# A change to a kernel

A Trainium2 kernel in raw Bass. Each change is traced through the code before it is run; then its result is given, and at the end why.

## The inputs

From the reference program:

~~~python
kernel_name = 'mk_cond_resid_d4_seqx_r8_717b29'
~~~

The reference program's inputs, by name, type and shape:

~~~text
x: float32 [32, 32, 512]
itok_B_0_15: int32 [32]
itok_B_0_2: int32 [32]
itok_B_3_7: int32 [32]
itok_Bx16_0_63: int32 [32, 16]
itok_B_207_1644: int32 [32]
L0_cond_weights: float32 [16, 32, 32]
L1_cond_W: float32 [512, 512]
L1_cond_lora_A: float32 [5, 512, 32]
L1_cond_lora_B_w: float32 [512, 32]
L2_cond_weight: float32 [8, 512, 512]
L3_cond_Wq: float32 [4096, 512]
L3_cond_Wk: float32 [1024, 512]
L3_cond_Wv: float32 [1024, 512]
L3_cond_Wo: float32 [512, 4096]
L3_cond_q_norm_w: float32 [128]
L3_cond_k_norm_w: float32 [128]
L3_cond_k_cache: float32 [64, 32, 8, 128]
L3_cond_v_cache: float32 [64, 32, 8, 128]
~~~

## The kernel

This version passes the check below. Parts that the changes do not touch are left out, as marked.

~~~python
from contextlib import ExitStack
import concourse.bass as bass
import numpy as np
from concourse import mybir
F32 = mybir.dt.float32
F32R = mybir.dt.float32r
I32 = mybir.dt.int32
ALU = mybir.AluOpType
ACT = mybir.ActivationFunctionType
AX_X = mybir.AxisListType.X
P = 128
BANK = 512
B, S, H = 32, 32, 512
TOK = B * S
TT = TOK // P
BT = P // S
KC = H // P
# ... lines 18 to 21 left out
D, HQ, HK = 128, 32, 8
REP = HQ // HK
QW = REP * D
WE = QW + 2 * D
QK = QW + D
PAGES, PS, NPP = 64, 32, 16
L = NPP * PS
KEYS = L + S
NCH = L // P
PPT = P // PS
QS = REP * S
PG = NPP + 1
POOL_PAGES = 6
# ... lines 35 to 37 left out
HALF = D // 2
# ... lines 39 to 44 left out
def f32(ap):
    return ap.bitcast(F32)
class Bench:
    def __init__(self, nc, ctx, prefix):
        self.nc, self.ctx, self.prefix = nc, ctx, prefix
    def sb(self, name, shape, dt=F32):
        return self.ctx.enter_context(self.nc.sbuf_tensor(f"{self.prefix}_{name}", shape, dt))
    def psum(self, name, shape):
        return self.ctx.enter_context(self.nc.psum_tensor(f"{self.prefix}_{name}", shape, F32))
    def sem(self, name):
        return self.ctx.enter_context(self.nc.semaphore(f"{self.prefix}_{name}"))
def three_pass(pe, out, w_hi, w_lo, x_hi, x_lo, first, last):
    pe.matmul(out, w_lo, x_hi, start=first, stop=False)
    pe.matmul(out, w_hi, x_lo, start=False, stop=False)
    return pe.matmul(out, w_hi, x_hi, start=False, stop=last)
def stage_layers(nc, inp, ident, xT_hi, xT_lo, tabs, len_i, x, spare_a, spare_b, wn0, w_in, x3_d):
    with ExitStack() as ctx:
        m = Bench(nc, ctx, "lay")
        room = tabs[:].rearrange("p a t d -> p (a t d)")
# ... lines 64 to 86 left out
        inv = m.sb("inv", [P, HALF])
# ... lines 88 to 94 left out
        ps = [m.psum(f"ps{i}", [P, BANK]) for i in range(8)]
# ... lines 96 to 173 left out
        with nc.Block() as block:
            @block.sync
            def _(sp):
# ... lines 177 to 179 left out
                for i in range(2):
                    half = slice(i * TT // 2, (i + 1) * TT // 2)
# ... lines 182 to 202 left out
            def _(pool):
# ... lines 204 to 218 left out
                lo, hi = slice(0, HALF), slice(HALF, D)
                def table(i, half, values, weights):
# ... lines 221 to 228 left out
            def _(pe):
# ... lines 230 to 232 left out
                for n, u in enumerate(uses):
                    kind, i = u
                    bank = ps[n % 8]
# ... lines 236 to 284 left out
            def _(act):
# ... lines 286 to 292 left out
                for i, u in enumerate(uses):
                    bank, kind, j = ps[i % 8], *u
# ... lines 295 to 324 left out
            def _(dve):
# ... lines 326 to 375 left out
                for i, u in enumerate(uses):
                    bank, kind, j = ps[i % 8], *u
# ... lines 378 to 426 left out
def pages_of(nc, table, b, first, count, engine):
    return nc.values_load_multi_w_load_instructions(table[0:1, bass.ds(b * NPP + first, count)], engines=[engine],
                                                    min_val=0, max_val=PAGES - 1,
                                                    skip_runtime_bounds_check_because=IN_RANGE)[1]
# ... lines 431 to 437 left out
def load_value_page(eng, inp, tile, j, page, sem):
    v_pages = inp["L3_cond_v_cache"].rearrange("g s h d -> g s (h d)")
    r = slice(j % PPT * PS, (j % PPT + 1) * PS)
    eng.dma_start(tile[r, j // PPT, :], v_pages[bass.ds(page, 1)].rearrange("a s c -> (a s) c")).then_inc(sem, 16)
def load_head(eng, inp, c, tile, sem):
    src = inp["wqkv_t"][bass.ds(c, 1)].rearrange("a (k p) e -> p (a k) e", p=P)
    eng.dma_start(tile, src).then_inc(sem, 16)
def stage_project(nc, inp, ident, xT_hi, xT_lo, tabs, wn0, w_in0, table, q0, kT0, vc0, kq_in0, v_in0, q_d, k_d, v_d):
    with ExitStack() as ctx:
        m = Bench(nc, ctx, "prj")
        wn = [wn0, m.sb("wn1", [P, KC, WE])]
# ... lines 449 to 461 left out
        ps = [m.psum(f"ps{i}", [P, 2 * BANK]) for i in range(2)]
        pt = m.psum("pt", [P, 2 * BANK])
        w_in = [w_in0, m.sem("w_in1")]
# ... lines 465 to 473 left out
        normed = m.sem("normed")
        pool_step = m.sem("pool_step")
        turned = m.sem("turned")
# ... lines 477 to 481 left out
        UNROLL = 2 * TT
# ... lines 483 to 491 left out
        with nc.Block() as block:
            @block.sync
            def _(sp):
                sp.sem_inc(stage_free, 2)
                load_head(sp, inp, 1, wn[1][:], w_in[1])
                sp.dma_start(table[:], inp["itok_Bx16_0_63"].rearrange("(a b) j -> a (b j)", a=1)).then_inc(ids_in, 16)
                sp.wait_ge(ids_in, 16)
                def body(it, j, tail):
                    n, c, t, slot = it * UNROLL + j, it * 2 + j // TT, j % TT, j // TT
# ... lines 501 to 507 left out
                    sp.dma_start(q_d[tile, bass.ds(c, 1)].rearrange("b a d x -> d (b a) x"),
                                 qst[j % 2][:, :, 0:QS]).then_inc(stored, 16)
                    sp.dma_start(k_d[tile, :, bass.ds(c * S, S)].rearrange("b d x -> d b x"),
                                 qst[j % 2][:, :, QS:ST]).then_inc(stored, 16)
                    sp.wait_ge(v_staged, n + 1)
                    sp.dma_start(v_d[t, :, bass.ds(c * D, D)], vst[j % 4][:]).then_inc(stored, 16)
# ... lines 514 to 527 left out
            def _(pe):
                def multiply(j):
                    t, slot = j % TT, j // TT % 2
# ... lines 531 to 539 left out
                def body(it, j, tail):
                    n, c, t, slot = it * UNROLL + j, it * 2 + j // TT, j % TT, j // TT
                    if not (tail and j >= UNROLL - 2):
                        pe.wait_ge(roped, n + 1)
                        pe.wait_ge(v_staged, n + 1)
                        if t == TT - 2:
                            pe.wait_ge(w_lo_done, (c + 2) * KC)
                        multiply(j + 2)
                    pe.wait_ge(normed, n + 1)
                    pe.wait_ge(q_staged, n + 2)
                    for h in range(REP + 1):
                        o = pt[:, h * P:(h + 1) * P]
                        last = pe.transpose(o, qn[j % 2][:, h * P:(h + 1) * P], ident[:])
                    last.then_inc(turned, 1)
                loop(pe, body)
            @block.scalar
            def _(act):
                act.sem_inc(q_staged, 2)
                act.wait_ge(w_in[0], 16)
                for k in range(KC):
                    act.activation(wt_hi[0][:, k, :], wn[0][:, k, :], ACT.Copy).then_inc(w_hi_done, 1)
                def squares(j, n):
# ... lines 562 to 564 left out
                    act.activation(sq[j % 2][:, 0:QW], ps[j % 2][:, 0:QW], ACT.Square).then_inc(q_squared, 1)
                    act.wait_ge(k_roped, n + 1)
                    act.activation(sq[j % 2][:, QW:QK], ps[j % 2][:, QW:QK], ACT.Square).then_inc(squared, 1)
                    if not isinstance(n, int) or n >= 4:
                        act.wait_ge(stage_free, n - 1)
                    act.activation(vst[j % 4][:], ps[j % 2][:, QK:WE], ACT.Copy).then_inc(v_staged, 1)
                squares(0, 0)
                squares(1, 1)
                def body(it, j, tail):
                    n, c, t, slot = it * UNROLL + j, it * 2 + j // TT, j % TT, j // TT
                    if split_at(t, tail and slot == 1):
                        if t == 0:
                            act.wait_ge(w_in[1 - slot], (it + 1 + slot) * 16)
                        k = t // 2
                        act.activation(wt_hi[1 - slot][:, k, :], wn[1 - slot][:, k, :], ACT.Copy).then_inc(w_hi_done, 1)
                    if not (tail and j >= UNROLL - 2):
                        squares(j + 2, n + 2)
                    act.wait_ge(turned, n + 1)
# ... lines 583 to 586 left out
                    act.activation(qst[j % 2][:, :, QS:ST], k_src, ACT.Copy).then_inc(q_staged, 1)
                loop(act, body)
            @block.vector
            def _(dve):
                v = nc.vector
                def split_lo(k, slot, done):
                    dve.wait_ge(w_hi_done, done)
                    v.tensor_tensor(wt_lo[slot][:, k, :], wn[slot][:, k, :], f32(wt_hi[slot][:, k, :]),
                                    ALU.subtract).then_inc(w_lo_done, 1)
                for k in range(KC):
                    split_lo(k, 0, k + 1)
                def rope(j, n):
                    t, s = j % TT, j % 2
                    dve.wait_ge(mm_done, n + 1)
                    if not isinstance(n, int) or n >= 2:
                        dve.wait_ge(normed, n - 1)
# ... lines 603 to 605 left out
                    lo, hi = slice(0, HALF), slice(HALF, D)
# ... lines 607 to 609 left out
                    v.tensor_tensor(tb[s][:, QW + HALF:QK], k[:, lo], sn_k[:, t, hi], ALU.mult).then_inc(k_roped, 1)
# ... lines 611 to 613 left out
                    v.tensor_tensor(b[:, :, hi], q[:, :, lo], sn_q[:, t:t + 1, hi].broadcast_to([P, REP, HALF]), ALU.mult).then_inc(roped, 1)
# ... lines 615 to 618 left out
                def body(it, j, tail):
                    n, c, t, slot = it * UNROLL + j, it * 2 + j // TT, j % TT, j // TT
                    if split_at(t, tail and slot == 1):
                        k = t // 2
                        split_lo(k, 1 - slot, (c + 1) * KC + k + 1)
                    if not (tail and j >= UNROLL - 2):
                        rope(j + 2, n + 2)
                loop(dve, body)
            @block.gpsimd
            def _(pool):
                g = nc.gpsimd
                g.memset(power[:], -0.5)
                g.memset(floor[:], D * EPS).then_inc(pool_step, 1)
                pool.wait_ge(pool_step, 1)
                def body(it, j, tail):
                    n, s = it * UNROLL + j, j % 2
                    pool.wait_ge(roped, n + 1)
                    g.tensor_tensor(ta[s][:], ta[s][:], tb[s][:], ALU.add).then_inc(pool_step, 1)
                    pool.wait_ge(reduced, n + 1)
                    pool.wait_ge(q_staged, n + 1)
                    g.tensor_tensor(rs[s][:], ss[s][:], floor[:], ALU.add).then_inc(pool_step, 1)
                    pool.wait_ge(pool_step, n * 3 + 3)
                    g.tensor_tensor(rstd[s][:], rs[s][:], power[:], ALU.pow).then_inc(pool_step, 1)
                    pool.wait_ge(pool_step, n * 3 + 4)
                    r = rstd[s][:].rearrange("p (h a) -> p h a", a=1).broadcast_to([P, REP + 1, D])
                    rows = lambda x: x[s][:].rearrange("p (h d) -> p h d", h=REP + 1)
                    g.tensor_tensor(rows(qn), rows(ta), r, ALU.mult).then_inc(normed, 1)
                loop(pool, body)
SL = 8
# ... lines 648 to 654 stand in the diff
    SPLITS = 4
    EARLY = 7
    with ExitStack() as ctx:
        m = Bench(nc, ctx, "att")
        PA = (PG + 1) // 2
        KA, KB = PA * PS, (PG - PA) * PS
        PAD = 2 * KA
# ... lines 662 to 687 stand in the diff
        k_hi_done = m.sem("k_hi_done")
        q_hi_done = m.sem("q_hi_done")
        k_split = m.sem("k_split")
        q_split = m.sem("q_split")
        v_pool_in = [m.sem(f"v_pool_in{i}") for i in range(2)]
        numbered = m.sem("numbered")
        padded = m.sem("padded")
        masked = m.sem("masked")
        may_reduce = m.sem("may_reduce")
        scored = m.sem("scored")
# ... lines 698 to 717 stand in the diff
                load_value_page(eng, inp, vc[slot], j, pages[j], v_in[slot])
        with nc.Block() as block:
            @block.sync
# ... lines 721 to 728 stand in the diff
                    load_wo(sp, inp, i, wo[i], wo_in[i])
                def body(it, tail):
                    for slot in range(2):
                        b = it * 2 + slot
                        if not tail:
                            pages = pages_of(nc, table, b + 2, 0, NPP, mybir.EngineType.SP)
                            sp.wait_ge(q_split, (b + 1) * HK)
                            sp.wait_ge(k_split, (b + 1) * HK)
                            load_keys(sp, b + 2, slot, pages)
                            sp.wait_ge(valued, (b + 1) * HK)
                            load_values(sp, b + 2, slot, pages)
                        sp.wait_ge(o_staged, (b + 1) * (HK // GROUP) + 2)
                        sp.dma_start(o_d[bass.ds(b, 1)].rearrange("a d x -> (a d) x"),
                                     ost[slot][:].rearrange("p h x -> p (h x)")).then_inc(o_stored[slot], 16)
# ... lines 743 to 748 stand in the diff
            @block.gpsimd
            def _(pool):
                g = nc.gpsimd
                g.iota(key_no[:, 0:L], pattern=[[1, L]], base=0, channel_multiplier=0,
                       allow_small_or_imprecise_dtypes=True).then_inc(numbered, 1)
                g.memset(key_no[:, L:KEYS], -1.0).then_inc(numbered, 1)
                g.memset(key_no[:, KEYS:PAD], MASKED).then_inc(numbered, 1)
                pages0 = pages_of(nc, table, 0, NPP - POOL_PAGES, POOL_PAGES, mybir.EngineType.Pool)
                def load_first(pages):
                    for i in pages:
                        load_value_page(pool, inp, vc[0], NPP - POOL_PAGES + i, pages0[i], v_pool_in[0])
                def split(j, n):
                    pool.wait_ge(k_hi_done, n + 1)
                    g.tensor_tensor(k_lo[j % SPLITS][:], kT[j // HK % 2][:, :, j % HK, :], f32(k_hi[j % SPLITS][:]),
                                    ALU.subtract).then_inc(k_split, 1)
                def body(it, j, first, tail):
                    split(j, it * UNROLL + j)
                    i = (j % HK + 1) % HK
                    b = j // HK + (i < 1)
                    if i < POOL_PAGES and not (first and b < 1) and not (tail and b >= 2):
                        page, = pages_of(nc, table, it * 2 + b, NPP - POOL_PAGES + i, 1, mybir.EngineType.Pool)
                        if not (first and b < 2):
                            pool.wait_ge(valued, (it * 2 + b - 1) * HK)
                        load_value_page(pool, inp, vc[b % 2], NPP - POOL_PAGES + i, page, v_pool_in[b % 2])
                for j in range(UNROLL):
                    body(0, j, True, False)
                    if j in (1, 2):
                        load_first(range((j - 1) * POOL_PAGES // 2, j * POOL_PAGES // 2))
                with pool.Fori(1, B // 2 - 1) as it:
                    for j in range(UNROLL):
                        body(it, j, False, False)
                for j in range(UNROLL):
# ... lines 781 to 841 stand in the diff
                for j in range(UNROLL):
                    body(B // 2 - 1, j, True)
            @block.vector
            def _(dve):
                v = nc.vector
# ... lines 847 to 908 stand in the diff
                with dve.Fori(0, B // 2 - 1) as it:
                    for j in range(UNROLL):
                        body(it, j, False)
                for j in range(UNROLL):
                    body(B // 2 - 1, j, True)
# ... lines 914 to 929 stand in the diff
                    if j % HK == 0:
                        act.wait_ge(kq_in[j // HK % 2], (it + j // UNROLL + 1) * 16 * (PG + 1))
# ... lines 932 to 956 stand in the diff
                                       po[g % 2][:].rearrange("p (h q) -> p h q", h=GROUP), ACT.Copy).then_inc(o_staged, 1)
                with act.Fori(0, B // 2 - 1) as it:
                    for j in range(UNROLL):
# ... lines 960 to 966 stand in the diff
    UNROLL = 2 * Q
    CS = CH // SL
    WG = 2
    with ExitStack() as ctx:
        m = Bench(nc, ctx, "out")
        wt_hi = m.sb("wt_hi", [P, CH, H], F32R)
        wt_lo = m.sb("wt_lo", [P, CH, H], F32R)
# ... lines 974 to 984 stand in the diff
        unit_done = m.sem("unit_done")
        summed = m.sem("summed")
        stored = [m.sem(f"stored{i}") for i in range(2)]
        with nc.Block() as block:
            @block.sync
            def _(sp):
                def load_o(it, i):
# ... lines 992 to 997 stand in the diff
                load_o(0, 0)
                for s in range(2, SL):
                    sp.wait_ge(w_hi, (s - 1) * CS // WG)
                    sp.wait_ge(w_lo, (s - 1) * CS // WG)
                    load_wo(sp, inp, s, wn[s % 2], w_in[s % 2])
                    if s == 3:
                        load_o(0, 1)
                def store(t, s):
                    sp.wait_ge(summed, t + 1)
                    sp.dma_start(out_d[bass.ds(t, 1)].rearrange("a p h -> (a p) h"), y[s]).then_inc(stored[s], 16)
                def body(it, i, first, tail):
                    u = it * UNROLL + i
                    if not (tail and i + 2 >= UNROLL):
                        sp.wait_ge(o_lo_done, u + 1)
                        if (i + 2) % Q == 0 and not (first and i + 2 == Q):
                            sp.wait_ge(summed, it * 2 + (i + 2) // Q - 1)
                        load_o(it, i + 2)
                    if i % Q == 1 and not (first and i == 1):
                        store(it * 2 + i // Q - 1, (i // Q + 1) % 2)
# ... lines 1017 to 1027 left out
            def _(pe):
                def body(it, i, tail):
                    u, q = it * UNROLL + i, i % Q
                    pe.wait_ge(o_lo_done, u + 1)
                    if isinstance(it, int) and i < Q:
                        pe.wait_ge(w_lo, (q + 1) * CQ // WG)
                    if q == 0 and not (isinstance(it, int) and it == 0):
                        pe.wait_ge(summed, it * 2 + i // Q - 1)
                    for c in range(CQ):
                        w = q * CQ + c
                        last = three_pass(pe, py[i // Q][:], o_hi[i % 2][:, c, :], o_lo[i % 2][:, c, :], wt_hi[:, w, :],
                                          wt_lo[:, w, :], w == 0, w == CH - 1)
                    last.then_inc(unit_done, 1)
                for i in range(UNROLL):
                    body(0, i, False)
                with pe.Fori(1, TT // 2) as it:
                    for i in range(UNROLL):
                        body(it, i, False)
            @block.scalar
            def _(act):
                def split_w(q):
                    for c in range(q * CQ, (q + 1) * CQ, WG):
                        s = c // CS
                        act.wait_ge(w_in[s % 2], 16 * (s // 2 + 1))
# ... lines 1052 to 1058 stand in the diff
                    dst = o_hi[i % 2][:].rearrange("p c (b t) -> p c b t", b=BT)
                    act.activation(dst, src, ACT.Copy).then_inc(o_hi_done, 1)
                for i in range(UNROLL):
                    if i < Q:
# ... lines 1063 to 1068 stand in the diff
            def _(dve):
                v = nc.vector
                def split_w(q):
                    for c in range(q * CQ, (q + 1) * CQ, WG):
                        s = c // CS
                        dve.wait_ge(w_hi, c // WG + 1)
                        v.tensor_tensor(wt_lo[:, c:c + WG, :], wn[s % 2][:, c % CS:c % CS + WG, :],
                                        f32(wt_hi[:, c:c + WG, :]), ALU.subtract).then_inc(w_lo, 1)
# ... lines 1077 to 1082 left out
                def body(it, i, peeled):
                    u = it * UNROLL + i
                    dve.wait_ge(o_hi_done, u + 1)
                    src = o_n[i % 2][:].rearrange("p b (c t) -> p c b t", c=CQ)
                    dst = o_lo[i % 2][:].rearrange("p c (b t) -> p c b t", b=BT)
                    hi = f32(o_hi[i % 2][:]).rearrange("p c (b t) -> p c b t", b=BT)
                    v.tensor_tensor(dst, src, hi, ALU.subtract).then_inc(o_lo_done, 1)
                    if i == 1 and not peeled:
                        add(it * 2 - 1, 1, it - 1, isinstance(it, int))
                    if i == Q + 1:
                        add(it * 2, 0, it, peeled)
# ... lines 1094 to 1099 left out
                with dve.Fori(2, TT // 2) as it:
                    for i in range(UNROLL):
                        body(it, i, False)
                add(TT - 1, 1, TT // 2 - 1, False)
def program(nc, inp, out):
    x3_d = nc.dram_tensor("x3_scratch", [TT, P, H], F32).ap()
    q_d = nc.dram_tensor("q_scratch", [B, HK, D, QS], F32).ap()
# ... lines 1107 to 1112 stand in the diff
        room_a = m.sb("room_a", [P, PG * HK * PS])
        room_b = m.sb("room_b", [P, NCH * HK * D])
        x = room_a[:, 0:TT * H].rearrange("p (t h) -> p t h", t=TT)
        wn0 = room_b[:, 0:KC * WE].rearrange("p (k e) -> p k e", k=KC)
        kT0 = room_a[:].rearrange("p (j h t) -> p j h t", j=PG, h=HK)
        vc0 = room_b[:].rearrange("p (c x) -> p c x", c=NCH)
        q0 = m.sb("q0", [P, HK, QS])
        kq_in0, v_in0 = m.sem("kq_in0"), m.sem("v_in0")
        table = m.sb("table", [1, B * NPP], I32)
        len_i = m.sb("len_i", [P, B], I32)
        with ExitStack() as early:
            e = Bench(nc, early, "early")
            xT_hi = e.sb("xT_hi", [P, KC, TOK], F32R)
            xT_lo = e.sb("xT_lo", [P, KC, TOK], F32R)
            tabs = e.sb("tabs", [P, 4, TT, D])
            w_in = e.sem("w_in")
            stage_layers(nc, inp, ident, xT_hi, xT_lo, tabs, len_i, x, q0[:].rearrange("p h q -> p (h q)"), room_b[:, KC * WE:], wn0, w_in, x3_d)
            stage_project(nc, inp, ident, xT_hi, xT_lo, tabs, wn0, w_in, table, q0, kT0, vc0, kq_in0, v_in0, q_d, k_d, v_d)
# ... lines 1131 to 1138 stand in the diff
def inverse_frequencies():
    return (np.float32(1.0) / np.power(np.float32(THETA), np.arange(0, D, 2, dtype=np.float32) / np.float32(D))).astype(np.float32)
def laid_out(inputs):
    a = {n: np.asarray(inputs[n]) for n in INPUTS}
    heads = lambda n: a[n].reshape(HK, -1, H)
# ... lines 1144 to 1166 left out
~~~

## The check

Each version is built for the chip and then run in the instruction-level simulator with its race detector on. The run must end, and the outputs must be finite and agree with the reference within bounds. A version can fail by a data race, a semaphore race, a deadlock, NaN or inf, wrong values, a read of memory that it has not written, or a refusal by the build. The simulator fills memory that was never written with NaN and refuses most reads of bytes that still belong to an earlier tile.

## Change 1, to the kernel above

~~~diff
--- before.py
+++ after.py
@@ -648,7 +648,7 @@
 def load_wo(eng, inp, s, tile, sem):
     w = HQ * D // SL
     eng.dma_start(tile[:], inp["wo_t"][s * w:(s + 1) * w].rearrange("(c p) o -> p c o", p=P)).then_inc(sem, 16)
-def stage_attend(nc, inp, ident, table, len_i, wo, wo_in, q0, kT0, vc0, kq_in0, v_in0, q_d, k_d, v_d, o_d):
+def stage_attend(nc, inp, ident, table, len_i, wo, wo_in, q0, kT0, vc0, kq_in0, v_in0, q_d, k_d, v_d, o_d, inv_d):
     GROUP = 4
     UNROLL = 2 * HK
     AHEAD = 4
@@ -662,26 +662,27 @@
         kT = [kT0, m.sb("kT1", [P, PG, HK, PS])]
         k_hi = [m.sb(f"k_hi{i}", [P, PG, PS], F32R) for i in range(SPLITS)]
         k_lo = [m.sb(f"k_lo{i}", [P, PG, PS], F32R) for i in range(SPLITS)]
-        q_hi = [m.sb(f"q_hi{i}", [P, QS], F32R) for i in range(SPLITS)]
-        q_lo = [m.sb(f"q_lo{i}", [P, QS], F32R) for i in range(SPLITS)]
+        q_hi = [m.sb(f"q_hi{i}", [P, GROUP, QS], F32R) for i in range(2)]
+        q_lo = [m.sb(f"q_lo{i}", [P, GROUP, QS], F32R) for i in range(2)]
         vc = [vc0, m.sb("vc1", [P, NCH, HK * D])]
         q = [q0, m.sb("q1", [P, HK, QS])]
-        vn = [m.sb(f"vn{i}", [S, HK * D]) for i in range(2)]
+        vz = [m.sb(f"vz{i}", [P, HK // GROUP, GROUP, D]) for i in range(2)]
         lens = m.sb("lens", [P, B])
         key_no = m.sb("key_no", [P, PAD])
         mask = [m.sb(f"mask{i}", [P, PAD]) for i in range(2)]
         neg = [m.sb(f"neg{i}", [P, PAD]) for i in range(2)]
         nmax = [m.sb(f"nmax{i}", [P, 1]) for i in range(2)]
-        prob = [m.sb(f"prob{i}", [P, KEYS]) for i in range(2)]
-        total = [m.sb(f"total{i}", [P, 1]) for i in range(2)]
-        inv = [m.sb(f"inv{i}", [P, 1]) for i in range(2)]
-        pT = [m.sb(f"pT{i}", [P, NCH + 1, P]) for i in range(2)]
+        prob = [m.sb(f"prob{i}", [P, GROUP, KEYS]) for i in range(2)]
+        pn = [m.sb(f"pn{i}", [P, GROUP, S]) for i in range(2)]
+        total = [m.sb(f"total{i}", [P, HK]) for i in range(2)]
+        inv = m.sb("inv", [P, B * HK])
+        invT = m.sb("invT", [P, 2, P])
+        pT = [m.sb(f"pT{i}", [P, NCH, P]) for i in range(2)]
+        pnT = [m.sb(f"pnT{i}", [P, P]) for i in range(2)]
         ost = [m.sb(f"ost{i}", [P, HK, P]) for i in range(2)]
         ps = [m.psum(f"ps{i}", [P, 2, BANK]) for i in range(2)]
-        pa = m.psum("pa", [P, BANK])
-        pb = m.psum("pb", [P, BANK])
+        pt = [m.psum(f"pt{i}", [P, BANK]) for i in range(2)]
         po = [m.psum(f"po{i}", [P, BANK]) for i in range(2)]
-        NA = 2
         lens_ready = m.sem("lens_ready")
         kq_in = [kq_in0, m.sem("kq_in1")]
         v_in = [v_in0, m.sem("v_in1")]
@@ -698,20 +699,31 @@
         maxed = m.sem("maxed")
         exped = m.sem("exped")
         inverted = m.sem("inverted")
-        normed = m.sem("normed")
-        turned_a = m.sem("turned_a")
-        turned_b = m.sem("turned_b")
-        out_a = m.sem("out_a")
-        out_b = m.sem("out_b")
+        turned = m.sem("turned")
+        new_turned = m.sem("new_turned")
+        inv_turned = m.sem("inv_turned")
+        kept = m.sem("kept")
+        new_kept = m.sem("new_kept")
+        inv_kept = m.sem("inv_kept")
+        inv_stored = m.sem("inv_stored")
+        zeroed = m.sem("zeroed")
+        gathered = m.sem("gathered")
         valued = m.sem("valued")
         o_staged = m.sem("o_staged")
         o_stored = [m.sem(f"o_stored{i}") for i in range(2)]
+        INV_AT = (GROUP - 1, UNROLL - 1)
+        def bank_of(j):
+            return (j // GROUP * (GROUP + 1) + j % GROUP) % 2
+        def new_bank_of(j):
+            return (j // GROUP * (GROUP + 1) + GROUP) % 2
         def load_keys(eng, b, slot, pages):
             load_new_keys(eng, q_d, k_d, b, q[slot], kT[slot], kq_in[slot])
             for j, page in enumerate(pages):
                 load_key_page(eng, inp, kT[slot], j, page, kq_in[slot])
         def load_new_values(eng, b, slot):
-            eng.dma_start(vn[slot][:], v_d[bass.ds(b, 1)].rearrange("a s c -> (a s) c")).then_inc(v_in[slot], 16)
+            for i in range(GROUP):
+                src = v_d[bass.ds(b, 1)].rearrange("a s (g h d) -> (a s) g h d", g=HK // GROUP, h=GROUP)
+                eng.dma_start(vz[slot][i * S:(i + 1) * S, :, i, :], src[:, :, i, :]).then_inc(v_in[slot], 16)
         def load_values(eng, b, slot, pages):
             load_new_values(eng, b, slot)
             for j in range(NPP - POOL_PAGES):
@@ -721,8 +733,9 @@
             def _(sp):
                 for slot in range(2):
                     sp.sem_inc(o_stored[slot], 16)
+                pages = pages_of(nc, table, 1, 0, NPP, mybir.EngineType.SP)
+                sp.wait_ge(zeroed, 2)
                 load_new_values(sp, 0, 0)
-                pages = pages_of(nc, table, 1, 0, NPP, mybir.EngineType.SP)
                 load_keys(sp, 1, 1, pages)
                 load_values(sp, 1, 1, pages)
                 for i in range(2):
@@ -743,6 +756,10 @@
                 with sp.Fori(0, B // 2 - 1) as it:
                     body(it, False)
                 body(B // 2 - 1, True)
+                for half in range(2):
+                    sp.wait_ge(inv_kept, half + 1)
+                    sp.dma_start(inv_d[half * P:(half + 1) * P, :], invT[:, half, :]).then_inc(inv_stored, 16)
+                sp.wait_ge(inv_stored, 32)
                 for slot in range(2):
                     sp.wait_ge(o_stored[slot], (B // 2 + 1) * 16)
                     sp.wait_ge(wo_in[slot], 16)
@@ -781,61 +798,78 @@
                     body(B // 2 - 1, j, False, True)
             @block.tensor
             def _(pe):
-                def scores(j, n):
+                def scores(j, n, group):
                     i, x = j % 2, j % SPLITS
-                    pe.wait_ge(q_split, n + 1)
+                    qh, ql = (a[j // GROUP % 2][:, j % GROUP, :] for a in (q_hi, q_lo))
+                    if j % GROUP == 0:
+                        pe.wait_ge(q_split, (group + 1) * GROUP)
                     pe.wait_ge(k_split, n + 1)
-                    three_pass(pe, ps[i][:, 0, 0:KA], q_hi[x][:], q_lo[x][:], k_hi[x][:, 0:PA, :], k_lo[x][:, 0:PA, :], True, True)
-                    three_pass(pe, ps[i][:, 1, 0:KB], q_hi[x][:], q_lo[x][:], k_hi[x][:, PA:PG, :], k_lo[x][:, PA:PG, :],
+                    three_pass(pe, ps[i][:, 0, 0:KA], qh, ql, k_hi[x][:, 0:PA, :], k_lo[x][:, 0:PA, :], True, True)
+                    three_pass(pe, ps[i][:, 1, 0:KB], qh, ql, k_hi[x][:, PA:PG, :], k_lo[x][:, PA:PG, :],
                                True, True).then_inc(scored, 1)
-                def turn(j):
-                    p = prob[j % 2]
-                    for c in range(NA, NCH):
-                        pe.transpose(pb[:, (c - NA) * P:(c - NA + 1) * P], p[:, c * P:(c + 1) * P], ident[:])
-                    pe.transpose(pb[0:S, (NCH - NA) * P:(NCH - NA + 1) * P], p[:, L:KEYS], ident[:]).then_inc(turned_b, 1)
-                    for c in range(NA):
-                        t = pe.transpose(pa[:, c * P:(c + 1) * P], p[:, c * P:(c + 1) * P], ident[:])
-                    t.then_inc(turned_a, 1)
+                def turn(j, bank):
+                    p = prob[j // GROUP % 2][:, j % GROUP, :]
+                    for c in range(NCH):
+                        t = pe.transpose(bank[:, c * P:(c + 1) * P], p[:, c * P:(c + 1) * P], ident[:])
+                    t.then_inc(turned, 1)
+                def turn_new(j, group, bank):
+                    pe.wait_ge(gathered, group + 1)
+                    pe.transpose(bank[:, 0:P], pn[j // GROUP % 2][:].rearrange("p h t -> p (h t)"), ident[:]).then_inc(new_turned, 1)
+                def turn_inv(half, bank):
+                    pe.wait_ge(inverted, (half + 1) * B // 2)
+                    pe.transpose(bank[:, P:2 * P], inv[:, half * P:(half + 1) * P], ident[:]).then_inc(inv_turned, 1)
                 def values(j, n):
                     s, h = j // HK % 2, j % HK
                     cols = slice(h * D, (h + 1) * D)
                     o = po[j // GROUP % 2][:, j % GROUP * P:(j % GROUP + 1) * P]
-                    pe.wait_ge(out_b, n + 1)
-                    for c in range(NA, NCH):
-                        pe.matmul(o, vc[s][:, c, cols], pT[j % 2][:, c, :], start=(c == NA), stop=False)
-                    pe.matmul(o, vn[s][:, cols], pT[j % 2][0:S, NCH, :], start=False, stop=False)
-                    pe.wait_ge(out_a, n + 1)
-                    for c in range(NA):
-                        t = pe.matmul(o, vc[s][:, c, cols], pT[j % 2][:, c, :], start=False, stop=(c == NA - 1))
-                    t.then_inc(valued, 1)
+                    pe.wait_ge(kept, n + 1)
+                    for c in range(NCH):
+                        pe.matmul(o, vc[s][:, c, cols], pT[j % 2][:, c, :], start=(c == 0 and j % GROUP == 0), stop=False)
+                def new_values(j, group):
+                    s, g = j // HK % 2, j // GROUP % 2
+                    pe.wait_ge(new_kept, group + 1)
+                    for h in range(GROUP):
+                        t = pe.matmul(po[g][:, h * P:(h + 1) * P], vz[s][:, g, h, :], pnT[g][:], start=False, stop=(h == GROUP - 1))
+                    t.then_inc(valued, GROUP)
                 pe.wait_ge(padded, 2)
-                scores(0, 0)
-                scores(1, 1)
+                scores(0, 0, 0)
+                scores(1, 1, 0)
                 for i in range(2):
                     pe.wait_ge(maxed, i + 1)
-                    scores(i + 2, i + 2)
-                    pe.wait_ge(normed, i + 1)
-                    if i:
-                        pe.wait_ge(out_a, i)
-                        pe.wait_ge(out_b, i)
-                    turn(i)
+                    scores(i + 2, i + 2, 0)
+                    pe.wait_ge(exped, i + 1)
+                    turn(i, pt[bank_of(i)])
                 def body(it, j, tail):
                     n = it * UNROLL + j
                     b = it * 2 + j // HK
+                    group = it * (UNROLL // GROUP) + j // GROUP
+                    late = tail and j + 2 >= UNROLL
                     if j % GROUP == 0:
-                        pe.wait_ge(o_staged, it * (UNROLL // GROUP) + j // GROUP + 1)
+                        pe.wait_ge(o_staged, group + 1)
                     if j % HK == 0:
-                        pe.wait_ge(v_in[j // HK], (it + 1) * (PG - POOL_PAGES) * 16)
+                        pe.wait_ge(v_in[j // HK], (it + 1) * (NPP - POOL_PAGES + GROUP) * 16)
                         pe.wait_ge(v_pool_in[j // HK], (it + 1) * POOL_PAGES * 16)
                     values(j, n)
                     if not (tail and j + AHEAD >= UNROLL):
                         pe.wait_ge(maxed, n + 3)
-                        scores(j + AHEAD, n + AHEAD)
-                    if not (tail and j + 2 >= UNROLL):
-                        pe.wait_ge(normed, n + 3)
-                        pe.wait_ge(out_a, n + 2)
-                        pe.wait_ge(out_b, n + 2)
-                        turn(j + 2)
+                        scores(j + AHEAD, n + AHEAD, group + 1)
+                    if j % GROUP == GROUP - 2:
+                        pe.wait_ge(kept, n + 1)
+                        turn_new(j, group, pt[new_bank_of(j)])
+                        if tail and j + 1 in INV_AT:
+                            turn_inv(INV_AT.index(j + 1), pt[new_bank_of(j)])
+                    if j % GROUP == GROUP - 1:
+                        new_values(j, group)
+                    if not late:
+                        x = j + 2
+                        pe.wait_ge(exped, n + 3)
+                        if x % GROUP == 0:
+                            pe.wait_ge(kept, n + 2)
+                        elif x % GROUP == 1:
+                            pe.wait_ge(new_kept, group + 1)
+                        else:
+                            pe.wait_ge(kept, n + 1)
+                        turn(x, pt[bank_of(x)])
                 with pe.Fori(0, B // 2 - 1) as it:
                     for j in range(UNROLL):
                         body(it, j, False)
@@ -847,62 +881,75 @@
                 for i in range(2):
                     v.memset(ps[i][:, 1, KB:KA], 0.0).then_inc(padded, 1)
                 v.tensor_copy(lens[:], len_i[:]).then_inc(lens_ready, 1)
+                for slot in range(2):
+                    v.memset(vz[slot][:], 0.0).then_inc(zeroed, 1)
                 def smallest(j):
                     halves = [a.rearrange("p (a k) -> p a k", a=2) for a in (neg[j % 2][:], mask[j // HK % 2][:])]
                     v.tensor_tensor_reduce(halves[0], halves[1], ps[j % 2][:, :, 0:KA], 1.0, 3.0e38,
                                            ALU.add, ALU.min, nmax[j % 2][:]).then_inc(maxed, 1)
                 def make_mask(b, slot):
                     v.tensor_scalar(mask[slot][:], key_no[:], lens[:, bass.ds(b, 1)], MASKED, ALU.is_ge, ALU.mult).then_inc(masked, 1)
-                def split_q(j, n, it):
-                    if not isinstance(n, int) or n >= SPLITS:
-                        dve.wait_ge(scored, n - SPLITS + 1)
-                    if j % HK == 0:
-                        dve.wait_ge(kq_in[j // HK % 2], (it + j // UNROLL + 1) * 16 * (PG + 1))
-                    src = q[j // HK % 2][:, j % HK, :]
-                    v.tensor_copy(q_hi[j % SPLITS][:], src).then_inc(q_hi_done, 1)
-                    dve.wait_ge(q_hi_done, n + 1)
-                    v.tensor_tensor(q_lo[j % SPLITS][:], src, f32(q_hi[j % SPLITS][:]), ALU.subtract).then_inc(q_split, 1)
+                def q_part(g, it):
+                    s, h = g * GROUP // HK % 2, g * GROUP % HK
+                    return q[s][:, h:h + GROUP, :], q_hi[g % 2], q_lo[g % 2]
+                def split_q_hi(g, it, group):
+                    if not isinstance(group, int) or group >= 2:
+                        dve.wait_ge(scored, (group - 1) * GROUP)
+                    if g * GROUP % HK == 0:
+                        dve.wait_ge(kq_in[g * GROUP // HK % 2], (it + g * GROUP // UNROLL + 1) * 16 * (PG + 1))
+                    src, hi, lo = q_part(g, it)
+                    v.tensor_copy(hi[:], src).then_inc(q_hi_done, 1)
+                def split_q_lo(g, it, group):
+                    dve.wait_ge(q_hi_done, group + 1)
+                    src, hi, lo = q_part(g, it)
+                    v.tensor_tensor(lo[:], src, f32(hi[:]), ALU.subtract).then_inc(q_split, GROUP)
                 def minimum(j, n, b):
                     dve.wait_ge(scored, n + 1)
+                    if not isinstance(n, int) or n >= 2:
+                        dve.wait_ge(exped, n - 1)
                     if j % HK == 0:
                         dve.wait_ge(masked, b + 1)
                     dve.sem_inc(may_reduce, 1)
                     smallest(j)
-                def normalize(j, n):
+                def gather(j, n):
                     dve.wait_ge(exped, n + 1)
-                    v.reciprocal(inv[j % 2][:], total[j % 2][:]).then_inc(inverted, 1)
-                    dve.wait_ge(inverted, n + 1)
-                    v.tensor_scalar(prob[j % 2][:], prob[j % 2][:], inv[j % 2][:, 0:1], None, ALU.mult).then_inc(normed, 1)
+                    v.tensor_copy(pn[j // GROUP % 2][:], prob[j // GROUP % 2][:, :, L:KEYS]).then_inc(gathered, 1)
+                def invert(j, n, b):
+                    s = j // HK % 2
+                    dve.wait_ge(exped, n + 1)
+                    v.reciprocal(inv[:, bass.ds(b * HK, HK)], total[s][:]).then_inc(inverted, 1)
                 def keep(j, n):
-                    dve.wait_ge(turned_a, n + 1)
-                    v.tensor_copy(pT[j % 2][:, 0:NA, :], pa[:, 0:NA * P].rearrange("p (c q) -> p c q", c=NA)).then_inc(out_a, 1)
-                split_q(0, 0, 0)
-                split_q(1, 1, 0)
+                    dve.wait_ge(turned, n + 1)
+                    v.tensor_copy(pT[j % 2][:], pt[bank_of(j)][:].rearrange("p (c q) -> p c q", c=NCH)).then_inc(kept, 1)
+                split_q_hi(0, 0, 0)
+                split_q_lo(0, 0, 0)
                 dve.wait_ge(padded, 2)
                 dve.wait_ge(numbered, 3)
                 dve.wait_ge(lens_ready, 1)
                 make_mask(0, 0)
                 minimum(0, 0, 0)
-                split_q(2, 2, 0)
-                split_q(3, 3, 0)
+                split_q_hi(1, 0, 1)
+                split_q_lo(1, 0, 1)
                 minimum(1, 1, 0)
                 make_mask(1, 1)
-                normalize(0, 0)
                 keep(0, 0)
                 minimum(2, 2, 0)
-                normalize(1, 1)
-                for i in range(SPLITS, EARLY):
-                    split_q(i, i, 0)
                 def body(it, j, tail):
-                    n = it * UNROLL + j
+                    n, g = it * UNROLL + j, j // GROUP + 2
+                    group = it * (UNROLL // GROUP) + g
                     if not (tail and j + 3 >= UNROLL):
                         minimum(j + 3, n + 3, it * 2 + (j + 3) // HK)
                     if not (tail and j + 1 >= UNROLL):
                         keep(j + 1, n + 1)
-                    if not (tail and j + 2 >= UNROLL):
-                        normalize(j + 2, n + 2)
-                    if not (tail and j + EARLY >= UNROLL):
-                        split_q(j + EARLY, n + EARLY, it)
+                    if not (tail and g >= UNROLL // GROUP):
+                        if j % GROUP == 0:
+                            split_q_hi(g, it, group)
+                        if j % GROUP == 2:
+                            split_q_lo(g, it, group)
+                    if j % GROUP == 1:
+                        gather(j + 2, n + 2)
+                    if j % HK == HK - 3:
+                        invert(j + 2, n + 2, it * 2 + j // HK)
                     if not tail and j % HK == HK - 4:
                         dve.wait_ge(maxed, n + 4)
                         make_mask(it * 2 + 2 + j // HK, j // HK)
@@ -914,16 +961,21 @@
             @block.scalar
             def _(act):
                 act.sem_inc(o_staged, 2)
-                def exps(j, n):
-                    if not isinstance(n, int) or n >= 2:
-                        act.wait_ge(turned_a, n - 1)
+                def exps(j, n, b, group):
+                    s, h = j // HK % 2, j % HK
+                    if j % GROUP == 0 and (not isinstance(group, int) or group >= 2):
+                        act.wait_ge(new_turned, group - 1)
+                    if h == 0 and (not isinstance(b, int) or b >= 2):
+                        act.wait_ge(inverted, b - 1)
                     act.wait_ge(maxed, n + 1)
-                    act.activation(prob[j % 2][:], neg[j % 2][:, 0:KEYS], ACT.Exp, bias=nmax[j % 2][:, 0:1], scale=-1.0,
-                                   accum_out=total[j % 2][:]).then_inc(exped, 1)
-                def keep(j, n):
-                    act.wait_ge(turned_b, n + 1)
-                    act.activation(pT[j % 2][:, NA:NCH, :], pb[:, 0:(NCH - NA) * P].rearrange("p (c q) -> p c q", q=P), ACT.Copy)
-                    act.activation(pT[j % 2][0:S, NCH, :], pb[0:S, (NCH - NA) * P:(NCH - NA + 1) * P], ACT.Copy).then_inc(out_b, 1)
+                    act.activation(prob[j // GROUP % 2][:, j % GROUP, :], neg[j % 2][:, 0:KEYS], ACT.Exp, bias=nmax[j % 2][:, 0:1], scale=-1.0,
+                                   accum_out=total[s][:, h:h + 1]).then_inc(exped, 1)
+                def keep_new(j, group):
+                    act.wait_ge(new_turned, group + 1)
+                    act.activation(pnT[j // GROUP % 2][:], pt[new_bank_of(j)][:, 0:P], ACT.Copy).then_inc(new_kept, 1)
+                def keep_inv(half, j):
+                    act.wait_ge(inv_turned, half + 1)
+                    act.activation(invT[:, half, :], pt[new_bank_of(j)][:, P:2 * P], ACT.Copy).then_inc(inv_kept, 1)
                 def split_k(j, n, it):
                     if not isinstance(n, int) or n >= SPLITS:
                         act.wait_ge(scored, n - SPLITS + 1)
@@ -932,25 +984,27 @@
                     act.activation(k_hi[j % SPLITS][:], kT[j // HK % 2][:, :, j % HK, :], ACT.Copy).then_inc(k_hi_done, 1)
                 split_k(0, 0, 0)
                 split_k(1, 1, 0)
-                exps(0, 0)
+                exps(0, 0, 0, 0)
                 split_k(2, 2, 0)
                 split_k(3, 3, 0)
-                exps(1, 1)
-                keep(0, 0)
-                exps(2, 2)
+                exps(1, 1, 0, 0)
+                exps(2, 2, 0, 0)
                 for i in range(SPLITS, EARLY):
                     split_k(i, i, 0)
                 def body(it, j, tail):
                     n = it * UNROLL + j
-                    if not (tail and j + 1 >= UNROLL):
-                        keep(j + 1, n + 1)
+                    group = it * (UNROLL // GROUP) + j // GROUP
+                    if j % GROUP == GROUP - 1:
+                        if tail and j in INV_AT:
+                            keep_inv(INV_AT.index(j), j)
+                        keep_new(j, group)
                     if not (tail and j + 3 >= UNROLL):
-                        exps(j + 3, n + 3)
+                        exps(j + 3, n + 3, it * 2 + (j + 3) // HK, group + (j % GROUP + 3) // GROUP)
                     if not (tail and j + EARLY >= UNROLL):
                         split_k(j + EARLY, n + EARLY, it)
                     if j % GROUP == GROUP - 1:
                         g = j // GROUP
-                        act.wait_ge(valued, n + 1)
+                        act.wait_ge(valued, (group + 1) * GROUP)
                         if g % 2 == 0:
                             act.wait_ge(o_stored[j // HK], (it + 1) * 16)
                         act.activation(ost[j // HK][:, g % 2 * GROUP:(g % 2 + 1) * GROUP, :],
@@ -960,7 +1014,7 @@
                         body(it, j, False)
                 for j in range(UNROLL):
                     body(B // 2 - 1, j, True)
-def stage_output(nc, inp, ident, wn, w_in, room, o_d, x3_d, out_d):
+def stage_output(nc, inp, ident, wn, w_in, room, room_b, o_d, inv_d, x3_d, out_d):
     CH = HQ * D // P
     Q = 4
     CQ = CH // Q
@@ -974,11 +1028,14 @@
         o_n = [m.sb(f"o_n{i}", [P, BT, CQ * S]) for i in range(2)]
         o_hi = [m.sb(f"o_hi{i}", [P, CQ, P], F32R) for i in range(2)]
         o_lo = [m.sb(f"o_lo{i}", [P, CQ, P], F32R) for i in range(2)]
+        inv = [room_b[:, i * BT * CQ * S:(i + 1) * BT * CQ * S].rearrange("p (b x) -> p b x", b=BT) for i in range(2)]
         x3, y = ([room[:, (2 * a + i) * H:(2 * a + i + 1) * H] for i in range(2)] for a in range(2))
         py = [m.psum(f"py{i}", [P, BANK]) for i in range(2)]
         w_hi = m.sem("w_hi")
         w_lo = m.sem("w_lo")
         o_in = [m.sem(f"o_in{i}") for i in range(2)]
+        inv_in = [m.sem(f"inv_in{i}") for i in range(2)]
+        o_scaled = m.sem("o_scaled")
         x3_in = [m.sem(f"x3_in{i}") for i in range(2)]
         o_hi_done = m.sem("o_hi_done")
         o_lo_done = m.sem("o_lo_done")
@@ -992,6 +1049,8 @@
                     t, q, s = it * 2 + i // Q, i % Q, i % 2
                     src = o_d[bass.ds(t * BT, BT), :, q * CQ * S:(q + 1) * CQ * S].rearrange("b d x -> d b x")
                     sp.dma_start(o_n[s][:], src).then_inc(o_in[s], 16)
+                    scale = inv_d[bass.ds(t * BT, BT), q * CQ * S:(q + 1) * CQ * S]
+                    sp.dma_start(inv[s], scale.partition_broadcast(P)).then_inc(inv_in[s], 16)
                     if q == 0:
                         x = x3_d[bass.ds(t, 1)].rearrange("a p h -> (a p) h")
                         sp.dma_start(x3[i // Q % 2], x).then_inc(x3_in[i // Q % 2], 16)
@@ -1052,7 +1111,7 @@
                         act.activation(wt_hi[:, c:c + WG, :], wn[s % 2][:, c % CS:c % CS + WG, :], ACT.Copy).then_inc(w_hi, 1)
                 def body(it, i):
                     u = it * UNROLL + i
-                    act.wait_ge(o_in[i % 2], (it * (UNROLL // 2) + i // 2 + 1) * 16)
+                    act.wait_ge(o_scaled, u + 1)
                     if not isinstance(u, int) or u >= 2:
                         act.wait_ge(unit_done, u - 1)
                     src = o_n[i % 2][:].rearrange("p b (c t) -> p c b t", c=CQ)
@@ -1063,6 +1122,17 @@
                         split_w(i)
                     body(0, i)
                 with act.Fori(1, TT // 2) as it:
+                    for i in range(UNROLL):
+                        body(it, i)
+            @block.gpsimd
+            def _(pool):
+                g = nc.gpsimd
+                def body(it, i):
+                    u, s = it * UNROLL + i, i % 2
+                    pool.wait_ge(o_in[s], (it * (UNROLL // 2) + i // 2 + 1) * 16)
+                    pool.wait_ge(inv_in[s], (it * (UNROLL // 2) + i // 2 + 1) * 16)
+                    g.tensor_tensor(o_n[s][:], o_n[s][:], inv[s], ALU.mult).then_inc(o_scaled, 1)
+                with pool.Fori(0, TT // 2) as it:
                     for i in range(UNROLL):
                         body(it, i)
             @block.vector
@@ -1107,6 +1177,7 @@
     k_d = nc.dram_tensor("k_scratch", [B, D, HK * S], F32).ap()
     v_d = nc.dram_tensor("v_scratch", [TT, P, HK * D], F32).ap()
     o_d = nc.dram_tensor("o_scratch", [B, D, HK * P], F32).ap()
+    inv_d = nc.dram_tensor("inv_scratch", [B * HK, P], F32).ap()
     with ExitStack() as ctx:
         m = Bench(nc, ctx, "all")
         ident = m.sb("ident", [P, P])
@@ -1131,8 +1202,8 @@
         wo = [m.sb(f"wo{i}", [P, HQ // SL, H]) for i in range(2)]
         wo_in = [m.sem(f"wo_in{i}") for i in range(2)]
         v_rows = v_d.rearrange("t (b s) c -> (t b) s c", s=S)
-        stage_attend(nc, inp, ident, table, len_i, wo, wo_in, q0, kT0, vc0, kq_in0, v_in0, q_d, k_d, v_rows, o_d)
-        stage_output(nc, inp, ident, wo, wo_in, room_a, o_d, x3_d, out.rearrange("(t b) s h -> t (b s) h", b=BT))
+        stage_attend(nc, inp, ident, table, len_i, wo, wo_in, q0, kT0, vc0, kq_in0, v_in0, q_d, k_d, v_rows, o_d, inv_d)
+        stage_output(nc, inp, ident, wo, wo_in, room_a, room_b, o_d, inv_d.rearrange("(b h) q -> b (h q)", b=B), x3_d, out.rearrange("(t b) s h -> t (b s) h", b=BT))
 INPUTS = ["x", "itok_B_0_15", "itok_B_0_2", "itok_B_3_7", "itok_Bx16_0_63", "itok_B_207_1644", "L0_cond_weights",
           "L1_cond_W", "L1_cond_lora_A", "L1_cond_lora_B_w", "L2_cond_weight", "L3_cond_Wq", "L3_cond_Wk", "L3_cond_Wv",
           "L3_cond_Wo", "L3_cond_q_norm_w", "L3_cond_k_norm_w", "L3_cond_k_cache", "L3_cond_v_cache"]
~~~

### Trace

1. Hunks in order.
- `stage_attend` gains `inv_d`.
- Buffers: `q_hi`/`q_lo` become two group tiles. `vn` becomes `vz` [128,2,4,128]. `prob` holds four heads. `pn`, `pnT`, `invT` are new, and `inv` grows to [128,256]. `pa`/`pb` become `pt[0..1]`.
- Semaphores: `normed`, `turned_a/b` and `out_a/b` go. `turned`, `new_turned`, `inv_turned`, `kept`, `new_kept`, `inv_kept`, `inv_stored`, `zeroed`, `gathered` arrive.
- SP: four diagonal `vz` DMAs, the `zeroed` wait, the `inv_d` stores.
- PE, DVE, ACT bodies are rewritten around groups of four heads.
- Output stage: `inv` in `room_b`, a Pool multiply, `o_scaled`.

2. Space. PSUM: `ps` 4 banks, `pt` 2, `po` 2, total 8. SBUF in attend: outer tiles 17408+16384+4096+2048+128+512+16384 = 56960 bytes. Attend tiles, with `prob` at 17408, come to about 117200. The sum of about 174200 is far below roughly 208 KiB.

3. Does the `pt` rotation overwrite unread data? PE order is turn 0,1,2,3,new0,4,5,6,7,new1,8. `bank_of` gives 0,1,0,1, new 0, then 1,0,1,0, new 1, then 0. It alternates, and 20 uses per trip keep parity, so x=16 lands on 20%2=0.
- turn(2), body n=0: `kept` 1, releasing turn 0.
- turn(3): `kept` 2.
- new0 at j=2: `kept` 3, releasing turn 2 in bank 0.
- turn(4) at j=2: `kept` n+2 = 4, releasing turn 3.
- turn(5) at j=3: `new_kept` 1, releasing new0.
- turn(6): `kept` 5.

Each wait names the bank's previous reader, so no PE write meets a DVE or ACT read in one bank.

4. `turn_inv` writes columns 128:256 of the bank holding new0. Could ACT read that bank meanwhile? In the tail ACT does `keep_inv`, waiting `inv_turned`, before `keep_new`; it reads nothing there earlier. turn(5)'s `new_kept` wait follows both ACT reads, since the ACT queue is FIFO. At j=14 nothing follows. `inverted` 16 and 32 match one increment per batch; b=31 is inverted in DVE body 13.

5. `po` accumulation: `start=(c == 0 and j % GROUP == 0)` clears the bank's bits only at head 0. The Trainium skill's PSUM page says a matmul without the first flag overwrites where the bit is clear and adds where set, and allows groups on disjoint columns with one first flag. Heads 1-3 therefore overwrite at c=0 and then add. `new_values` adds with all bits set. No other start hits the bank before group+2, which waits `o_staged` group+1; the initial 2 makes group 2 wait for one real staging.

6. New-key arithmetic. `pn` [q,h,t] is transposed to `pnT` rows h*32+t. `vz[:, g, h, :]` is nonzero only in rows h*32..h*32+31, so the product picks head h. Who zeroes the rest? DVE memsets both tiles, `sp.wait_ge(zeroed, 2)` precedes the first DMA, and later DMAs rewrite only the diagonal. The order reaches PE through `v_in`. Count: 10 pages + 4 = 14, equal to `NPP - POOL_PAGES + GROUP`. The slot-0 page loads sit in left-out project lines; the old count, 11 with one new-value DMA, implies 10.

7. Reuse of group tiles.
- `prob`: exps of group g waits `new_turned` g-1, so turn_new(g-2) is complete. PE had already turned that group, and `gathered` covered the DVE read.
- `pn`: gather(g) waits `exped` 4g+4, which sits behind that same wait.
- `pnT`: turn_new(g) follows new_values(g-2) in PE order.
- `pT`: keep(j+1) waits turn(j+1), issued after values(j-1).
- `neg`, `nmax`: the removed normalize once held the `exped` wait; `dve.wait_ge(exped, n - 1)` in minimum replaces it.
- `total`: b waits `inverted` b-1, releasing b-2.
- `q_hi`/`q_lo`: group waits `scored` (group-1)*4, all of group-2.

8. Deadlock, first trip. Prologue: DVE splits q groups 0 and 1, minimum 0..2, keep(0); ACT exps 0..2; PE scores 0..3, turns 0,1. DVE body 0: minimum(3) needs `scored` 4, `exped` 2, met; keep(1) needs `turned` 2, met; split_q_hi(2) needs `scored` 4. ACT body 0: exps(3) needs `maxed` 4. DVE body 1: minimum(4) needs `scored` 5 from PE body 0, which needs `maxed` 3, `q_split` 8, `k_split` 5; then gather needs `exped` 4. PE body 2: `gathered` 1, `kept` 4, `exped` 5, met by DVE bodies 1-2 and ACT body 1. PE body 3: `new_kept` 1 comes first in ACT body 3; ACT then waits `valued` 4, given by new_values. DVE body 4: split group 3 needs `scored` 8, from PE body 3; make_mask waits `maxed` 8, just issued.

9. Middle trip, it=1: scores at j=12 use group 8, `q_split` 36; split_q_lo(g=4) ran at j=10, group 8, bringing it to 36. exps(16) needs `new_turned` 7, from turn_new(6) at PE body 10, and `inverted` 3, reached at DVE body 5. Tail: DVE stops q splits at g>=4, PE stops scores at j=12, ACT exps at j=13. Counts agree.

10. Key wait for group g=4: slot 0, `it+1+1` loads of 17+1; g=2: slot 1, `it+1`. SP's `q_split` (b+1)*8 equals two increments of GROUP. Is a step of 4 legal? The skill says compute semaphores go by 1 in its brief constraints and states no refusal; a small risk remains, with every threshold a multiple of 4.

11. Output. `inv` row b*8+h transposes to `invT`, halves stored to 256 rows; `inv_stored` 32 ends both. The view [32,1024] matches `o_d` columns (h,q). Broadcast [128,4,256] matches `o_n`; two tiles use 2048 of `room_b`'s 4096 floats. Per slot `it*4 + i//2 + 1` fits. Reload waits `o_lo_done`, after DVE, after ACT, after `o_scaled`. Pool works only on SBUF. Dividing by the sum after the value product is linear, so the results stand.

12. Forecast: no fault found. The riskiest access is the shared `pt` bank at new transposes, closed by `pe.wait_ge(new_kept, group + 1)` before the next turn there. Remaining doubt is builder rules on GROUP-sized increments and the broadcast source. The version should pass.

Verdict before the run: it passes the check (chance of passing: 84 in 100).

### Result

The version passed the check. It also gave the right result on a Trainium2 chip.

## Why change 1 passed

A near version failed with a data race:

~~~text
PsumBankConflict: PSUM bank conflict (core 0): Activation READ(att_pt0) and the earlier PE WRITE(att_pt0) both use PSUM bank 4, partitions 0-31, and nothing orders them: the earlier instruction is PE instruction #6028 and engine Activation is only synchronized with PE instructions through #6027.
Prior Instruction I-7101 :  PE Matmult wait:S[att_inverted]>=16 out=[dt.float32@att_pt0_set+128:[[512, 128], [1, 128]]] in=[dt.float32@all_ident_set:[[128, 128], [1, 128]], dt.float32@att_inv_set:[[256, 128], [1, 128]]] start_tensor_calc=True stop_tensor_calc=True is_transpose=True tile_size=(128, 128) tile_position=(0, 0)  update:S[att_inv_turned]++1
[cut]
~~~

From that version to this one:

~~~diff
--- before.py
+++ after.py
@@ -996,7 +996,7 @@
                     group = it * (UNROLL // GROUP) + j // GROUP
                     if j % GROUP == GROUP - 1:
-                        keep_new(j, group)
                         if tail and j in INV_AT:
                             keep_inv(INV_AT.index(j), j)
+                        keep_new(j, group)
                     if not (tail and j + 3 >= UNROLL):
                         exps(j + 3, n + 3, it * 2 + (j + 3) // HK, group + (j % GROUP + 3) // GROUP)
~~~

The weakest place is the bank that two PE transposes share in the tail. At j=2 and j=14 of the tail, where `j + 1` is in `INV_AT`, PE issues `turn_new` into columns 0:P of `pt[new_bank_of(j)]`, then `turn_inv` into columns P:2 * P of the same bank. `new_turned` counts only the first.

In the near version `keep_new` ran first, and its `new_turned` wait reached PE only as far as that transpose. The message says this: Activation is synchronized with PE through #6027, while #6028, the write to `att_pt0_set+128` with `wait:S[att_inverted]>=16`, is unordered. Those fit half 0 at j=2, where `new_bank_of` gives 0. The message prints no text for the reading instruction. `keep_inv` waits `inv_turned`, which orders its own read, so `keep_new`'s is the read of that bank that is left.

Here `keep_inv` comes first and waits `inv_turned`, half + 1. By the tensor-engine page matmuls complete in program order, so that increment covers `turn_new` too, and both ACT reads follow both writes. Disjoint columns do not help: the PSUM page counts a collision per bank and quadrant, and the message names a bank and partitions. PE's next turn into that bank waits `new_kept`, the later of the two ACT reads.

The trace in hindsight. Step 4 decided it: it asked about an ACT read beside `turn_inv` and closed it with ACT "does `keep_inv`, waiting `inv_turned`, before `keep_new`", the very order the near version lacks.

Step 5 is false in "group+2, which waits `o_staged` group+1": the wait in group+2 is for group+3, and after the initial 2 that means group+1 real stagings. Its conclusion holds. Step 11 is false in "`inv` row b*8+h": that is a column of `inv`, and becomes a row of `invT`.

Step 10's doubt over increments of GROUP and step 12's over the broadcast source are settled by the pass for the build and by the chip run for the chip. Step 12 credits `pe.wait_ge(new_kept, group + 1)` with closing the shared bank. That wait guards only the next overwrite, and the lines that differ do not touch it, so it does not close the read beside `turn_inv`. Step 6 rested on left-out project lines for slot 0's first page loads.

To carry over. When two PE transposes with separate semaphores share one PSUM bank and PE waits for no read of that bank between them, check that the first read of that bank by another engine waits for the later transpose, even if it reads only the earlier one's columns.
